# Pairwise bilinear interaction of 32 embedding fields feeding a three-layer perceptron

A Trainium2 kernel in raw Bass, and a series of changes to it. Each change is traced through the code, then its result is given.

The batch of 1024 is handled as eight tiles of 128 rows; for each tile Pool gathers 32 embedding fields into one of three `emb` buffers. PE transposes the fields in parts (`turn_part`), DVE copies them to `emb_t`, and PE then forms 32 blocks per tile in three rotating PSUM slots `u_ps`, which DVE multiplies into the `prod_s` or `prod_t` ring. The 16 straight blocks are summed by ScalarE and DVE, and the 16 turned blocks by PE matmuls with `pick_sb`; the sums of each tile but the last pass through the perceptron while PE works on the next tile. `slot_filled` and `slot_emptied` count slot uses in one fixed order, `gathered` and `first_gathered` report landed rows, and `side_copied`, `mlp_mm`, `picked` and the `summed` counters order the remaining stages.

## The inputs

The reference program's inputs, by name, type and shape:

~~~text
dense_ctx: float32 [1024, 16]
ids: int32 [1024, 32]
tbl_0: float32 [12500, 64]
tbl_1: float32 [125000, 64]
tbl_2: float32 [1000, 64]
tbl_3: float32 [12500, 64]
tbl_4: float32 [12500, 64]
tbl_5: float32 [125000, 64]
tbl_6: float32 [12500, 64]
tbl_7: float32 [125000, 64]
tbl_8: float32 [1000, 64]
tbl_9: float32 [1000, 64]
tbl_10: float32 [1000, 64]
tbl_11: float32 [1000, 64]
tbl_12: float32 [1250, 64]
tbl_13: float32 [1000, 64]
tbl_14: float32 [1250, 64]
tbl_15: float32 [12500, 64]
tbl_16: float32 [1250, 64]
tbl_17: float32 [1000, 64]
tbl_18: float32 [12500, 64]
tbl_19: float32 [1250, 64]
tbl_20: float32 [12500, 64]
tbl_21: float32 [12500, 64]
tbl_22: float32 [1250, 64]
tbl_23: float32 [1000, 64]
tbl_24: float32 [1250, 64]
tbl_25: float32 [1250, 64]
tbl_26: float32 [1000, 64]
tbl_27: float32 [1000, 64]
tbl_28: float32 [1000, 64]
tbl_29: float32 [1000, 64]
tbl_30: float32 [1000, 64]
tbl_31: float32 [1000, 64]
W_top1: float32 [512, 512]
b_top1: float32 [512]
W_top2: float32 [512, 256]
b_top2: float32 [256]
W_top3: float32 [256, 1]
L0_rec_kernel: float32 [64, 496, 64]
~~~

## The kernel

This version passes the check below.

~~~python
from contextlib import ExitStack
import numpy as np
import concourse.bass as bass
from concourse import mybir
F32 = mybir.dt.float32
I32 = mybir.dt.int32
ALU = mybir.AluOpType
ACT = mybir.ActivationFunctionType
AX_X = mybir.AxisListType.X
P = 128
FIELDS = 32
EMBED = 64
BATCH = 1024
DENSE = 16
HID1, HID2 = 512, 256
TILES = BATCH // P
PAIRS = FIELDS * (FIELDS - 1) // 2
HALVES = 2
SLOTS = 8
BANK = SLOTS * EMBED
GROUPS = 4
GROUP = FIELDS // GROUPS
GROUP_PAIRS = GROUP // 2
def full(m, c):
    return [(m, SLOTS * c, SLOTS, 0)]
def ragged(a):
    m, i = GROUP_PAIRS * a, SLOTS * a
    return [(m + 1, i, 3, 0), (m + 2, i, 5, 3)], [(m, i, 1, 0), (m + 3, i, 7, 1)]
def plan_blocks():
    order = ["SS", "TSSTSS", "TSTTSTSTSS", "TSTTSTSTSTSTTT"]
    blocks = []
    for a in range(GROUPS):
        x, y = ragged(a)
        fulls = [full(GROUP_PAIRS * a + d, c) for d in range(GROUP_PAIRS) for c in range(a)]
        group = [*fulls[:2 * a], x, *fulls[2 * a:], y]
        if a == GROUPS - 1:
            group = [*fulls[:2 * a], x, *fulls[2 * a:3 * a], y, *fulls[3 * a:]]
        blocks += zip(group, [kind == "T" for kind in order[a]], strict=True)
    assert all(len(b) == 1 and b[0][2] == SLOTS for b, turned in blocks if turned)
    return blocks
PLAN = plan_blocks()
BLOCKS = [b for b, _ in PLAN]
TURNED = [t for _, t in PLAN]
NB = len(BLOCKS)
NT = sum(TURNED)
NS = NB - NT
T_INDEX = [sum(TURNED[:n]) for n in range(NB)]
S_INDEX = [n - T_INDEX[n] for n in range(NB)]
TURNED_AT = [n for n in range(NB) if TURNED[n]]
FIRST_PARTS = [(0, 4), (4, 6), (6, 8), (8, 10), (10, 12), (12, 14), (14, 16)]
PARTS = [(0, 8), (8, 12), (12, 16)]
def part_of(parts, n):
    return next(p for p, (_, stop) in enumerate(parts) if max(m for m, _, _, _ in BLOCKS[n]) < stop)
LOW = SLOTS // 2
ON_DVE = 4
USLOTS = 3
SRING = 5
TRING = 11
EMBS = 3
AHEAD = 8
FIRST_GATHERS = {16: ("turn", 0, 1), 20: ("turn", 0, 2), 24: ("u", 0, 5), 28: ("turn", 0, 3)}
SECOND_FROM = 8
def places(n):
    out = []
    for half in range(HALVES):
        for m, i0, w, at in BLOCKS[n]:
            out += [(half * SLOTS + at + d, i0 + d, 2 * m + half) for d in range(w) if i0 + d < 2 * m + half]
    return out
def act_slots(n):
    return [s for s, _, _ in places(n) if s < HALVES * SLOTS - ON_DVE]
ACT_COLUMN = [sum(len(act_slots(k)) for k in range(n) if not TURNED[k]) for n in range(NB)]
ON_ACT = sum(len(act_slots(n)) for n in range(NB) if not TURNED[n])
STRAIGHT = ON_ACT + NS * ON_DVE
S_CHUNKS = (STRAIGHT + DENSE) // P
T_CHUNKS = NT * HALVES * SLOTS // P
CHUNKS = S_CHUNKS + T_CHUNKS
QUAD = 32
PICK = T_CHUNKS * P
assert (STRAIGHT + DENSE) % P == 0 and (NT * HALVES * SLOTS) % P == 0 and CHUNKS == 4
def sum_place(b, half, d):
    return d % T_CHUNKS, QUAD * (half * HALVES + d // T_CHUNKS), b
def pair_row(i, j):
    return i * (2 * FIELDS - i - 1) // 2 + j - i - 1
def w1_rows():
    rows = [None] * (T_CHUNKS * P)
    for n in range(NB):
        if TURNED[n]:
            (m, i0, _, _), = BLOCKS[n]
            for half in range(HALVES):
                for d in range(SLOTS):
                    chunk, quad, place = sum_place(T_INDEX[n], half, d // 2)
                    rows[chunk * P + quad + 2 * place + d % 2] = pair_row(i0 + d, 2 * m + half)
    straight = [n for n in range(NB) if not TURNED[n]]
    rows += [pair_row(i, j) for n in straight for s, i, j in places(n) if s in act_slots(n)]
    rows += [pair_row(i, j) for n in straight for s, i, j in places(n) if s not in act_slots(n)]
    return rows + list(range(PAIRS, PAIRS + DENSE))
K_PER_LOAD = 2
K_WITH_PART = [4, 6, 8, 10, 12, 14, 16]
FIRST_TURN_AT = {0: 0, 2: 1, 4: 2, 6: 3, 10: 4, 16: 5, 21: 6}
EARLY_TURN_AT = 27
TURN_AT = {5: 1, 13: 2}
def slot_uses():
    uses = []
    for t in range(TILES):
        for n in range(NB):
            if t == 0 and n in FIRST_TURN_AT:
                uses.append(("turn", 0, FIRST_TURN_AT[n]))
            uses.append(("u", t, n))
            if t > 0 and n in TURN_AT:
                uses.append(("turn", t, TURN_AT[n]))
            if t + 1 < TILES and n == EARLY_TURN_AT:
                uses.append(("turn", t + 1, 0))
    return uses
SLOT_USE = {use: at for at, use in enumerate(slot_uses())}
def used(t, n):
    return SLOT_USE["u", t, n] + 1
def turned(t, n):
    return SLOT_USE["turn", t, part_of(PARTS if t else FIRST_PARTS, n)] + 1
assert all(turned(t, n) < used(t, n) for t in range(TILES) for n in range(NB))
PORTION = NT // 4
LATE_SPREAD_AT, HIDDEN1_AT, LATE_HIDDEN1_AT, HIDDEN2_AT, SUMS_AT, LATE_SUMS_AT, SPREAD_AT = 5, 9, 13, 18, 23, 27, 31
LAST_SPREAD_AT = 29
STEPS = 3
LOGIT = CHUNKS - 1
def build(nc, ids, tables, k_pairs, dense, w1, b1, w2, b2, w3, ident, pick, out):
    with ExitStack() as ctx:
        def sb(name, shape, dt=F32):
            return ctx.enter_context(nc.sbuf_tensor(name, shape, dt))
        def sem(name):
            return ctx.enter_context(nc.semaphore(name))
        k_sb = sb("k_sb", [P, NB * BANK])
        emb = [sb(f"emb{u}", [P, FIELDS * EMBED]) for u in range(EMBS)]
        emb_t = [sb(f"emb_t{u}", [P, FIELDS // 2, P]) for u in range(2)]
        prod_s = [sb(f"prod_s{s}", [P, HALVES * BANK]) for s in range(SRING)]
        prod_t = [sb(f"prod_t{s}", [P, HALVES * BANK]) for s in range(TRING)]
        h0 = [sb(f"h0_{t}", [P, STRAIGHT + DENSE]) for t in range(TILES)]
        h0_t = sb("h0_t", [P, CHUNKS, P])
        h1_t = sb("h1_t", [P, 4, P])
        h2_t = sb("h2_t", [P, 2, P])
        y_row = sb("y_row", [1, BATCH])
        w1_sb = sb("w1_sb", [P, 4, HID1])
        w2_sb = sb("w2_sb", [P, 4, HID2])
        w3_sb = sb("w3_sb", [P, 2])
        b1_sb = sb("b1_sb", [P, 4])
        b2_sb = sb("b2_sb", [P, 2])
        id_sb = sb("id_sb", [P, P])
        pick_sb = sb("pick_sb", [P, 62])
        ids_sb = sb("ids_sb", [P, TILES, FIELDS], I32)
        u_ps = [ctx.enter_context(nc.psum_tensor(f"u_ps{s}", [P, HALVES * BANK], F32)) for s in range(USLOTS)]
        side_ps = ctx.enter_context(nc.psum_tensor("side_ps", [P, 4, P], F32))
        acc_ps = ctx.enter_context(nc.psum_tensor("acc_ps", [P, 2, 2 * P], F32))
        first_ids_loaded = sem("first_ids_loaded")
        ids_loaded = sem("ids_loaded")
        id_loaded = sem("id_loaded")
        pick_loaded = sem("pick_loaded")
        weights_loaded = sem("weights_loaded")
        dense_loaded = sem("dense_loaded")
        first_gathered = [sem(f"first_gathered{p}") for p in range(len(FIRST_PARTS))]
        gathered = [[sem(f"gathered{b}_{p}") for p in range(len(PARTS))] for b in range(EMBS)]
        k_loaded = [sem(f"k_loaded{c}") for c in range(NB // K_PER_LOAD)]
        slot_filled = sem("slot_filled")
        slot_emptied = sem("slot_emptied")
        summed_v = sem("summed_v")
        summed_a = sem("summed_a")
        acc_copied = sem("acc_copied")
        picked = sem("picked")
        mlp_mm = sem("mlp_mm")
        logit_mm = sem("logit_mm")
        side_copied = sem("side_copied")
        last_turned = sem("last_turned")
        last_copied = sem("last_copied")
        last_h1_mm = sem("last_h1_mm")
        last_h1_a = sem("last_h1_a")
        last_h1_v = sem("last_h1_v")
        last_h2_mm = sem("last_h2_mm")
        last_h2_a = sem("last_h2_a")
        last_h2_v = sem("last_h2_v")
        y_copied = sem("y_copied")
        stored = sem("stored")
        last = TILES - 1
        h1_ps = [u_ps[SLOT_USE["u", last, n] % USLOTS][:, half * BANK:half * BANK + P]
                 for n in (NB - 3, NB - 2) for half in range(2)]
        h2_ps = [u_ps[SLOT_USE["u", last, NB - 1] % USLOTS][:, half * BANK:half * BANK + P] for half in range(2)]
        spread_ps = acc_ps[:, (last + 1) % 2].rearrange("p (c b) -> p c b", c=S_CHUNKS)
        block = ctx.enter_context(nc.Block())
        @block.gpsimd
        def _(pool):
            pool.wait_ge(first_ids_loaded, 16)
            for t in range(TILES):
                if t == 1:
                    pool.wait_ge(ids_loaded, 16)
                for f in range(FIELDS):
                    parts = PARTS if t else FIRST_PARTS
                    part = next(p for p, (_, stop) in enumerate(parts) if f < 2 * stop)
                    arrived = gathered[t % EMBS][part] if t else first_gathered[part]
                    since = SECOND_FROM + f // 2 if t == 1 else (t - 1) * NB + f - AHEAD
                    if t > 0:
                        pool.wait_ge(slot_emptied, used(since // NB, since % NB))
                    elif f in FIRST_GATHERS:
                        pool.wait_ge(slot_emptied, SLOT_USE[FIRST_GATHERS[f]] + 1)
                    nc.gpsimd.indirect_dma_start(
                        emb[t % EMBS][:, f * EMBED:(f + 1) * EMBED], None, tables[f],
                        bass.IndirectOffsetOnAxis(ap=ids_sb[:, t, f:f + 1], axis=0),
                    ).then_inc(arrived, 16)
        @block.sync
        def _(sp):
            by_tile = ids.rearrange("(t p) f -> p t f", p=P)
            sp.dma_start(ids_sb[:, 0], by_tile[:, 0]).then_inc(first_ids_loaded, 16)
            sp.dma_start(id_sb[:], ident).then_inc(id_loaded, 16)
            sp.dma_start(ids_sb[:, 1:], by_tile[:, 1:]).then_inc(ids_loaded, 16)
            c = 0
            for p, stop in enumerate(K_WITH_PART):
                while c < stop:
                    if c == 1 or (c > 1 and c == K_WITH_PART[p - 1]):
                        first, last = FIRST_PARTS[p]
                        sp.wait_ge(first_gathered[p], 16 * 2 * (last - first))
                    cols = slice(c * K_PER_LOAD * BANK, (c + 1) * K_PER_LOAD * BANK)
                    sp.dma_start(k_sb[:, cols], k_pairs[:, cols]).then_inc(k_loaded[c], 16)
                    c += 1
            sp.dma_start(pick_sb[:], pick).then_inc(pick_loaded, 16)
            for t in range(TILES):
                sp.dma_start(h0[t][:, STRAIGHT:], dense[bass.ts(t, P), :]).then_inc(dense_loaded, 16)
            sp.dma_start(w1_sb[:], w1.rearrange("(c p) n -> p c n", p=P)).then_inc(weights_loaded, 16)
            sp.dma_start(w2_sb[:], w2.rearrange("(c p) n -> p c n", p=P)).then_inc(weights_loaded, 16)
            sp.dma_start(w3_sb[:], w3).then_inc(weights_loaded, 16)
            sp.dma_start(b1_sb[:], b1).then_inc(weights_loaded, 16)
            sp.dma_start(b2_sb[:], b2).then_inc(weights_loaded, 16)
            for t in range(TILES):
                sp.wait_ge(y_copied, t + 1)
                sp.dma_start(out[:, bass.ts(t, P)], y_row[:, bass.ts(t, P)]).then_inc(stored, 16)
            sp.wait_ge(stored, 16 * TILES)
        @block.scalar
        def _(act):
            def sum_block(t, n):
                act.wait_ge(slot_emptied, used(t, n))
                product = prod_s[(t * NS + S_INDEX[n]) % SRING]
                for at, s in enumerate(act_slots(n)):
                    slot = product[:, s * EMBED:(s + 1) * EMBED]
                    column = ACT_COLUMN[n] + at
                    done = nc.scalar.activation(slot, slot, ACT.Copy, accum_out=acc_ps[:, t % 2, column:column + 1])
                done.then_inc(summed_a, 1)
            def copy_acc(t):
                act.wait_ge(summed_a, (t + 1) * NS)
                nc.scalar.activation(h0[t][:, :ON_ACT], acc_ps[:, t % 2, :ON_ACT], ACT.Copy).then_inc(acc_copied, 1)
            def copy_spread(t):
                act.wait_ge(mlp_mm, 3 * t + 1)
                nc.scalar.activation(h0_t[:], side_ps[:], ACT.Copy).then_inc(side_copied, 1)
            def hidden1(t):
                act.wait_ge(mlp_mm, 3 * t + 2)
                for m in range(4):
                    done = nc.scalar.activation(h1_t[:, m], side_ps[:, m], ACT.Relu, bias=b1_sb[:, m:m + 1])
                done.then_inc(side_copied, 1)
            def hidden2(t):
                act.wait_ge(mlp_mm, 3 * t + 3)
                for m in range(2):
                    done = nc.scalar.activation(h2_t[:, m], side_ps[:, m], ACT.Relu, bias=b2_sb[:, m:m + 1])
                done.then_inc(side_copied, 1)
            def copy_logit(t):
                act.wait_ge(logit_mm, t + 1)
                if t + 1 < TILES:
                    act.wait_ge(picked, (t + 1) * NT + PORTION)
                nc.scalar.activation(y_row[:, bass.ts(t, P)], side_ps[0:1, LOGIT], ACT.Copy).then_inc(y_copied, 1)
            for t in range(TILES):
                if t == 1:
                    act.wait_ge(weights_loaded, 80)
                for n in range(NB):
                    if not TURNED[n]:
                        sum_block(t, n)
                    if t > 0 and n == 0:
                        copy_acc(t - 1)
                    if t > 0 and n == LATE_SPREAD_AT:
                        copy_spread(t - 1)
                    if t > 0 and n == LATE_HIDDEN1_AT:
                        hidden1(t - 1)
                    if t > 0 and n == HIDDEN2_AT:
                        hidden2(t - 1)
                    if t > 0 and n == SUMS_AT:
                        copy_logit(t - 1)
            copy_acc(last)
            act.wait_ge(last_turned, 1)
            nc.scalar.activation(h0_t[:, T_CHUNKS:], spread_ps, ACT.Copy).then_inc(last_copied, 1)
            act.wait_ge(picked, TILES * NT)
            nc.scalar.activation(h0_t[:, :T_CHUNKS], side_ps[:, :T_CHUNKS], ACT.Copy).then_inc(last_copied, 1)
            for m in (0, 2):
                act.wait_ge(last_h1_mm, m + 1)
                nc.scalar.activation(h1_t[:, m], h1_ps[m], ACT.Relu, bias=b1_sb[:, m:m + 1]).then_inc(last_h1_a, 1)
            act.wait_ge(last_h2_mm, 1)
            nc.scalar.activation(h2_t[:, 0], h2_ps[0], ACT.Relu, bias=b2_sb[:, 0:1]).then_inc(last_h2_a, 1)
            copy_logit(last)
        @block.vector
        def _(dve):
            def copy_turned(t, part):
                at = SLOT_USE["turn", t, part]
                dve.wait_ge(slot_filled, at + 1)
                first, last = FIRST_PARTS[part] if t == 0 else PARTS[part]
                turned_half = u_ps[at % USLOTS][:].rearrange("p (h m b) -> p m h b", h=HALVES, b=P // 2)
                nc.vector.tensor_copy(emb_t[t % 2][:, first:last, :].rearrange("p m (h b) -> p m h b", h=HALVES),
                                      turned_half[:, :last - first]).then_inc(slot_emptied, 1)
            def multiply(t, n):
                at = SLOT_USE["u", t, n]
                dve.wait_ge(slot_filled, at + 1)
                u = u_ps[at % USLOTS][:].rearrange("p (h x) -> p h x", h=HALVES)
                if TURNED[n]:
                    at = t * NT + T_INDEX[n]
                    if at >= TRING:
                        dve.wait_ge(picked, at - TRING + 1)
                    (_, i0, _, _), = BLOCKS[n]
                    low = emb_t[t % 2][:, i0 // 2:i0 // 2 + LOW, :].rearrange("p k b -> p (k b)")
                    done = nc.vector.tensor_tensor(
                        prod_t[at % TRING][:].rearrange("p (h x) -> p h x", h=HALVES), u,
                        low.unsqueeze(1).to_broadcast([P, HALVES, BANK]), ALU.mult)
                else:
                    at = t * NS + S_INDEX[n]
                    if at >= SRING:
                        dve.wait_ge(summed_a, at - SRING + 1)
                        dve.wait_ge(summed_v, at - SRING + 1)
                    product = prod_s[at % SRING][:].rearrange("p (h x) -> p h x", h=HALVES)
                    for _, i0, w, s in BLOCKS[n]:
                        cols = slice(s * EMBED, (s + w) * EMBED)
                        low = emb[t % EMBS][:, i0 * EMBED:(i0 + w) * EMBED]
                        done = nc.vector.tensor_tensor(
                            product[:, :, cols], u[:, :, cols],
                            low.unsqueeze(1).to_broadcast([P, HALVES, w * EMBED]), ALU.mult)
                done.then_inc(slot_emptied, 1)
            def sum_block(t, n):
                dve.wait_ge(slot_emptied, used(t, n))
                product = prod_s[(t * NS + S_INDEX[n]) % SRING]
                cols = slice((HALVES * SLOTS - ON_DVE) * EMBED, HALVES * SLOTS * EMBED)
                column = ON_ACT + S_INDEX[n] * ON_DVE
                nc.vector.tensor_reduce(h0[t][:, column:column + ON_DVE],
                                        product[:, cols].rearrange("p (n e) -> p n e", e=EMBED), AX_X, ALU.add,
                                        ).then_inc(summed_v, 1)
            for t in range(TILES):
                for n in range(NB):
                    if t == 0 and n in FIRST_TURN_AT:
                        copy_turned(0, FIRST_TURN_AT[n])
                    multiply(t, n)
                    if t > 0 and n in TURN_AT:
                        copy_turned(t, TURN_AT[n])
                    if t + 1 < TILES and n == EARLY_TURN_AT:
                        copy_turned(t + 1, 0)
                    if n > 0 and not TURNED[n - 1]:
                        sum_block(t, n - 1)
                if not TURNED[NB - 1]:
                    sum_block(t, NB - 1)
            dve.wait_ge(weights_loaded, 80)
            for m in (1, 3):
                dve.wait_ge(last_h1_mm, m + 1)
                nc.vector.tensor_scalar(h1_t[:, m], h1_ps[m], b1_sb[:, m:m + 1], 0.0, ALU.add, ALU.max,
                                        ).then_inc(last_h1_v, 1)
            dve.wait_ge(last_h2_mm, 2)
            nc.vector.tensor_scalar(h2_t[:, 1], h2_ps[1], b2_sb[:, 1:2], 0.0, ALU.add, ALU.max).then_inc(last_h2_v, 1)
        @block.tensor
        def _(pe):
            def slot_free(at):
                if at >= USLOTS:
                    pe.wait_ge(slot_emptied, at - USLOTS + 1)
                return u_ps[at % USLOTS]
            def turn_part(t, part):
                if t == 0:
                    first, stop = FIRST_PARTS[part]
                    pe.wait_ge(first_gathered[part], 16 * 2 * (stop - first))
                else:
                    first, stop = PARTS[part]
                    fills = t // EMBS if t % EMBS == 0 else t // EMBS + 1
                    pe.wait_ge(gathered[t % EMBS][part], 16 * 2 * (stop - first) * fills)
                u = slot_free(SLOT_USE["turn", t, part])
                for m in range(first, stop):
                    for half in range(HALVES):
                        rows = slice(half * P // 2, (half + 1) * P // 2)
                        at = half * BANK + (m - first) * P // 2
                        done = nc.tensor.transpose(u[:, at:at + P // 2],
                                                   emb[t % EMBS][rows, 2 * m * EMBED:(2 * m + 2) * EMBED],
                                                   id_sb[rows, rows])
                done.then_inc(slot_filled, 1)
            def block_u(t, n):
                pe.wait_ge(slot_emptied, turned(t, n))
                u = slot_free(SLOT_USE["u", t, n])
                if t == 0:
                    pe.wait_ge(k_loaded[n // K_PER_LOAD], 16)
                for m, _, w, s in BLOCKS[n]:
                    if TURNED[n]:
                        for d in range(LOW):
                            for half in range(HALVES):
                                rows = slice(half * EMBED, (half + 1) * EMBED)
                                done = nc.tensor.matmul(
                                    u[:, half * BANK + d * P:half * BANK + (d + 1) * P],
                                    k_sb[rows, n * BANK + d * P:n * BANK + (d + 1) * P],
                                    emb_t[t % 2][rows, m], start=True, stop=True)
                        continue
                    for half in range(HALVES):
                        rows = slice(half * EMBED, (half + 1) * EMBED)
                        done = nc.tensor.matmul(
                            u[:, half * BANK + s * EMBED:half * BANK + (s + w) * EMBED],
                            emb_t[t % 2][rows, m],
                            k_sb[rows, n * BANK + s * EMBED:n * BANK + (s + w) * EMBED], start=True, stop=True)
                done.then_inc(slot_filled, 1)
            def pick_sums(t, first, stop):
                for b in range(first, stop):
                    at = t * NT + b
                    pe.wait_ge(slot_emptied, used(t, TURNED_AT[b]))
                    for half in range(HALVES):
                        for d in range(0, LOW, T_CHUNKS):
                            _, quad, place = sum_place(b, half, d)
                            cols = slice(half * BANK + d * P, half * BANK + d * P + PICK)
                            done = nc.tensor.matmul(
                                side_ps[quad:quad + QUAD, :T_CHUNKS].rearrange("p c b -> p (c b)"),
                                pick_sb[:, 30 - 2 * place:62 - 2 * place], prod_t[at % TRING][:, cols],
                                start=(b == 0), stop=(b == NT - 1))
                    done.then_inc(picked, 1)
            def sums(t):
                if t > 0:
                    logit(t - 1)
                pick_sums(t, 0, PORTION)
            def late_sums(t):
                if t > 0:
                    pe.wait_ge(y_copied, t)
                pick_sums(t, PORTION, 2 * PORTION)
            def late_spread(t):
                pick_sums(t, 3 * PORTION, NT)
                spread_straight(t, side_ps[:, T_CHUNKS:]).then_inc(mlp_mm, 1)
            def spread_straight(t, to):
                pe.wait_ge(summed_v, (t + 1) * NS)
                pe.wait_ge(acc_copied, t + 1)
                for c in range(S_CHUNKS):
                    done = nc.tensor.transpose(to[:, c], h0[t][:, c * P:(c + 1) * P], id_sb[:])
                return done
            def hidden1(t, portion):
                if portion == 0:
                    pe.wait_ge(side_copied, STEPS * t + 1)
                for m in range(2 * portion, 2 * portion + 2):
                    for c in range(4):
                        done = nc.tensor.matmul(side_ps[:, m], w1_sb[:, c, m * P:(m + 1) * P], h0_t[:, c],
                                                start=(c == 0), stop=(c == 3))
                if portion == 1:
                    done.then_inc(mlp_mm, 1)
            def hidden2(t):
                pe.wait_ge(side_copied, STEPS * t + 2)
                for m in range(2):
                    for c in range(4):
                        done = nc.tensor.matmul(side_ps[:, m], w2_sb[:, c, m * P:(m + 1) * P], h1_t[:, c],
                                                start=(c == 0), stop=(c == 3))
                done.then_inc(mlp_mm, 1)
            def logit(t):
                pe.wait_ge(side_copied, STEPS * t + 3)
                logit_sums().then_inc(logit_mm, 1)
            def logit_sums():
                for c in range(2):
                    done = nc.tensor.matmul(side_ps[0:1, LOGIT], w3_sb[:, c:c + 1], h2_t[:, c],
                                            start=(c == 0), stop=(c == 1))
                return done
            def last_hidden1(c):
                pe.wait_ge(slot_emptied, used(last, NB - 2))
                for m in range(4):
                    done = nc.tensor.matmul(h1_ps[m], w1_sb[:, c, m * P:(m + 1) * P], h0_t[:, c],
                                            start=(c == T_CHUNKS), stop=(c == T_CHUNKS - 1))
                    if c == T_CHUNKS - 1:
                        done.then_inc(last_h1_mm, 1)
            def last_hidden2():
                pe.wait_ge(slot_emptied, used(last, NB - 1))
                for c in range(4):
                    if c % 2 == 0:
                        pe.wait_ge(last_h1_a, c // 2 + 1)
                    else:
                        pe.wait_ge(last_h1_v, c // 2 + 1)
                    for m in range(2):
                        done = nc.tensor.matmul(h2_ps[m], w2_sb[:, c, m * P:(m + 1) * P], h1_t[:, c],
                                                start=(c == 0), stop=(c == 3))
                        if c == 3:
                            done.then_inc(last_h2_mm, 1)
            pe.wait_ge(id_loaded, 16)
            for t in range(TILES):
                if t == 1:
                    pe.wait_ge(weights_loaded, 80)
                    pe.wait_ge(dense_loaded, 16 * TILES)
                for n in range(NB):
                    if t == 0 and n in FIRST_TURN_AT:
                        turn_part(0, FIRST_TURN_AT[n])
                    block_u(t, n)
                    if t > 0:
                        if n == LATE_SPREAD_AT:
                            late_spread(t - 1)
                        if n == HIDDEN1_AT:
                            hidden1(t - 1, 0)
                        if n == LATE_HIDDEN1_AT:
                            hidden1(t - 1, 1)
                        if n == HIDDEN2_AT:
                            hidden2(t - 1)
                        if n in TURN_AT:
                            turn_part(t, TURN_AT[n])
                    if n == SUMS_AT:
                        if t == 0:
                            pe.wait_ge(pick_loaded, 16)
                        sums(t)
                    if n == LATE_SUMS_AT:
                        late_sums(t)
                    if n == EARLY_TURN_AT and t + 1 < TILES:
                        turn_part(t + 1, 0)
                    if n == (SPREAD_AT if t + 1 < TILES else LAST_SPREAD_AT):
                        pick_sums(t, 2 * PORTION, 3 * PORTION)
            pick_sums(last, 3 * PORTION, NT - 1)
            spread_straight(last, spread_ps).then_inc(last_turned, 1)
            pick_sums(last, NT - 1, NT)
            pe.wait_ge(last_copied, 1)
            for c in range(T_CHUNKS, CHUNKS):
                last_hidden1(c)
            pe.wait_ge(last_copied, 2)
            for c in range(T_CHUNKS):
                last_hidden1(c)
            last_hidden2()
            pe.wait_ge(last_h2_a, 1)
            pe.wait_ge(last_h2_v, 1)
            logit_sums().then_inc(logit_mm, 1)
def by_partition(v):
    return np.ascontiguousarray(np.asarray(v).reshape(-1, P).T)
def k_by_block(k):
    order = np.full((HALVES, NB, SLOTS), PAIRS)
    for n in range(NB):
        for s, i, j in places(n):
            order[s // SLOTS, n, s % SLOTS] = pair_row(i, j)
    padded = np.concatenate([k, np.zeros((EMBED, 1, EMBED), k.dtype)], axis=1)
    return np.concatenate([padded[:, order[half].reshape(-1)].reshape(EMBED, -1) for half in range(HALVES)])
def kernel(**inputs):
    import concourse.bacc as bacc
    from concourse.bass_utils import run_bass_kernel_spmd
    pick = np.zeros((P, 62), np.float32)
    pick[:EMBED, 30] = 1
    pick[EMBED:, 31] = 1
    arrays = {
        "ids": np.asarray(inputs["ids"]),
        "k_pairs": np.ascontiguousarray(k_by_block(np.asarray(inputs["L0_rec_kernel"]))),
        "dense": np.asarray(inputs["dense_ctx"]),
        "w1": np.asarray(inputs["W_top1"])[w1_rows()],
        "b1": by_partition(inputs["b_top1"]),
        "w2": np.asarray(inputs["W_top2"]),
        "b2": by_partition(inputs["b_top2"]),
        "w3": by_partition(inputs["W_top3"]),
        "ident": np.eye(P, dtype=np.float32),
        "pick": pick,
    }
    for f in range(FIELDS):
        arrays[f"tbl_{f}"] = np.asarray(inputs[f"tbl_{f}"])
    nc = bacc.Bacc("TRN2", target_bir_lowering=False, num_devices=1)
    ap = {n: nc.dram_tensor(n, a.shape, mybir.dt.from_np(a.dtype), kind="ExternalInput").ap()
          for n, a in arrays.items()}
    out = nc.dram_tensor("out", (1, BATCH), F32, kind="ExternalOutput").ap()
    build(nc, ap["ids"], [ap[f"tbl_{f}"] for f in range(FIELDS)], ap["k_pairs"], ap["dense"],
          ap["w1"], ap["b1"], ap["w2"], ap["b2"], ap["w3"], ap["ident"], ap["pick"], out)
    r = run_bass_kernel_spmd(nc, [arrays], core_ids=[0])
    return r.results[0]["out"].reshape(BATCH, 1)
~~~

## The check

Each version is built for the chip and then run in the instruction-level simulator with its race detector on. The run must end, and the outputs must be finite and agree with the reference within bounds. A version can fail by a data race (a PSUM bank conflict among them), a semaphore race, a deadlock, NaN or inf, wrong values, a read of memory that it has not written, or a refusal by the build. The simulator fills memory that was never written with NaN and refuses most reads of bytes that still belong to an earlier tile.

## Change 1, to the kernel above

~~~diff
--- before.py
+++ after.py
@@ -57,9 +57,9 @@
 SRING = 5
 TRING = 11
 EMBS = 3
-AHEAD = 8
-FIRST_GATHERS = {16: ("turn", 0, 1), 20: ("turn", 0, 2), 24: ("u", 0, 5), 28: ("turn", 0, 3)}
-SECOND_FROM = 8
+BEHIND = 6
+FIRST_GATHERS = {16: ("turn", 0, 1), 18: ("u", 0, 2), 20: ("turn", 0, 2), 23: ("u", 0, 4), 24: ("u", 0, 5),
+                 27: ("turn", 0, 3), 29: ("u", 0, 6), 31: ("u", 0, 7)}
 def places(n):
     out = []
     for half in range(HALVES):
@@ -193,7 +193,7 @@
                     parts = PARTS if t else FIRST_PARTS
                     part = next(p for p, (_, stop) in enumerate(parts) if f < 2 * stop)
                     arrived = gathered[t % EMBS][part] if t else first_gathered[part]
-                    since = SECOND_FROM + f // 2 if t == 1 else (t - 1) * NB + f - AHEAD
+                    since = (t - 1) * NB + f + BEHIND
                     if t > 0:
                         pool.wait_ge(slot_emptied, used(since // NB, since % NB))
                     elif f in FIRST_GATHERS:
~~~

The change makes each gather of a later tile wait on `slot_emptied` for the block `BEHIND` places past its own index, and lists eight pacing points in `FIRST_GATHERS`. Two things are to be checked: whether every block a gather waits for can be emptied without that gather's own data, and whether the first tile's gathers can all issue before the `turn_part` calls and `k_sb` loads that wait on `first_gathered`.

With `NB` = 32, `since = (t - 1) * NB + f + BEHIND` names block f + 6 of tile t - 1 for f up to 25, and blocks 0 to 5 of tile t for f = 26 to 31. Blocks 0 to 7 use pairs m below 8, so they need only part 0, fields 0 to 15. Those gathers wait for blocks 6 to 21 of tile t - 1, and `turn_part(t, 0)` stands after block 27 there. Part 1 waits for blocks 22 to 29 and is turned after block 5 of tile t. Part 2 waits up to block 5 and is turned after block 13. Every turn stands on PE behind the blocks its gathers need.

In tile 0, fields 0 to 15 have no pacing wait, and the last entry of `FIRST_GATHERS` is `("u", 0, 7)`. Part 3, turned before block 6, waits only for turn 1 and block 2. Parts 4 to 6 are turned before blocks 10, 16 and 21. Blocks 0 to 7 use `k_sb` chunks 0 to 3, gated on nothing beyond `first_gathered[0]`. Chunk 8 is the first gated on paced fields, so no circle forms.

Verdict: it passes the check.

Result: the version passed the check.

## Change 2, on top of change 1

~~~diff
--- before.py
+++ after.py
@@ -58,6 +58,7 @@
 TRING = 11
 EMBS = 3
 BEHIND = 6
+OWED = 2
 FIRST_GATHERS = {16: ("turn", 0, 1), 18: ("u", 0, 2), 20: ("turn", 0, 2), 23: ("u", 0, 4), 24: ("u", 0, 5),
                  27: ("turn", 0, 3), 29: ("u", 0, 6), 31: ("u", 0, 7)}
 def places(n):
@@ -158,6 +159,7 @@
         first_gathered = [sem(f"first_gathered{p}") for p in range(len(FIRST_PARTS))]
         gathered = [[sem(f"gathered{b}_{p}") for p in range(len(PARTS))] for b in range(EMBS)]
         k_loaded = [sem(f"k_loaded{c}") for c in range(NB // K_PER_LOAD)]
+        issued = sem("issued")
         slot_filled = sem("slot_filled")
         slot_emptied = sem("slot_emptied")
         summed_v = sem("summed_v")
@@ -202,6 +204,8 @@
                         emb[t % EMBS][:, f * EMBED:(f + 1) * EMBED], None, tables[f],
                         bass.IndirectOffsetOnAxis(ap=ids_sb[:, t, f:f + 1], axis=0),
                     ).then_inc(arrived, 16)
+                    if t > 0:
+                        pool.nop().then_inc(issued, 1)
         @block.sync
         def _(sp):
             by_tile = ids.rearrange("(t p) f -> p t f", p=P)
@@ -374,6 +378,9 @@
                                                    id_sb[rows, rows])
                 done.then_inc(slot_filled, 1)
             def block_u(t, n):
+                due = t * NB + n - OWED - BEHIND
+                if 0 <= due < (TILES - 1) * FIELDS:
+                    pe.wait_ge(issued, due + 1)
                 pe.wait_ge(slot_emptied, turned(t, n))
                 u = slot_free(SLOT_USE["u", t, n])
                 if t == 0:
~~~

The change has Pool increment a new semaphore `issued` with a `nop` after each later-tile gather, and has `block_u` wait on it for the gather `OWED + BEHIND` blocks back. Two things are to be checked: whether the gather each `block_u` waits for depends only on blocks that PE has already filled, and whether nothing reads an `issued` count as proof that gathered rows are in `emb`.

Later-tile gather g, numbered 0 to 223, waits for global block g + 6. For global block B, `due` is B - 8, so `block_u` needs gather B - 8 issued and therefore block B - 2 emptied. PE has already queued blocks through B - 1. DVE's multiply of B - 2 also needs ring space: the turned block 30, index 14, needs 16t + 4 picks, and `sums(t)` behind block 23 supplies exactly those; block 31 needs one more, from `late_sums(t)` behind block 27; straight blocks need sums five straight blocks back. The first wait is at block 8 of tile 0. Pool must first pass gather 31 of tile 0, which waits for block 7, already filled. Each wait is met from work ahead of it.

The increment sits on `pool.nop()`, and the Trainium skill's PSUM page says a nop's increment is no completion signal. The only wait on `issued` is in `block_u`, whose matmuls read `emb_t` and `k_sb`. Reads of `emb` start in `turn_part`, behind full `gathered` counts such as 16 * 2 * 8 = 256 per fill, put there by the gathers themselves. DVE's reads of `emb` follow through `slot_filled`.

Verdict: it passes the check.

Result: the version passed the check.

## Change 3, on top of change 1

~~~diff
--- before.py
+++ after.py
@@ -58,6 +58,7 @@
 TRING = 11
 EMBS = 3
 BEHIND = 6
+LANDED = 4
 FIRST_GATHERS = {16: ("turn", 0, 1), 18: ("u", 0, 2), 20: ("turn", 0, 2), 23: ("u", 0, 4), 24: ("u", 0, 5),
                  27: ("turn", 0, 3), 29: ("u", 0, 6), 31: ("u", 0, 7)}
 def places(n):
@@ -373,7 +374,16 @@
                                                    emb[t % EMBS][rows, 2 * m * EMBED:(2 * m + 2) * EMBED],
                                                    id_sb[rows, rows])
                 done.then_inc(slot_filled, 1)
+            def keep_pace(t, n):
+                g = t * NB + n - LANDED - BEHIND + FIELDS
+                to, f = g // FIELDS, g % FIELDS
+                if 0 < to < TILES:
+                    part = next(p for p, (_, stop) in enumerate(PARTS) if f < 2 * stop)
+                    first, stop = PARTS[part]
+                    fills = to // EMBS - (to % EMBS == 0)
+                    pe.wait_ge(gathered[to % EMBS][part], 16 * (2 * (stop - first) * fills + f - 2 * first + 1))
             def block_u(t, n):
+                keep_pace(t, n)
                 pe.wait_ge(slot_emptied, turned(t, n))
                 u = slot_free(SLOT_USE["u", t, n])
                 if t == 0:
~~~

The change adds `keep_pace`, which makes `block_u` wait on a `gathered` semaphore for a count reached partway through a part's gathers. Two things are to be checked: whether each count waited for is determined by completed gathers while others in flight increment the same semaphore, and whether every gather so awaited depends only on blocks that PE has already filled.

`keep_pace` computes `g = t * NB + n - LANDED - BEHIND + FIELDS`, which is t * 32 + n + 22. In tile 0 it first reaches 32 at n = 10, giving `to` = 1, f = 0, part 0 and `fills` = 0. PE then waits for `gathered[1][0]` to reach 16 * (0 + 0 + 1) = 16.

Part 0 has 16 gathers, each adding 16 to that one semaphore. Gathers 0 to 3 of tile 1 wait only for blocks 6 to 9, all filled before block 10, and Pool's loop issues the next gather without waiting for the previous one to land. All four can be in flight, worth 64. The Trainium skill's DMA page says that early engine completions of a later DMA can fill the count of an earlier one. A count of 16 therefore names no particular gather, and the race detector refuses the wait.

The second place holds: the awaited gather needs block B - 4, while PE has filled through B - 1. On a chip the early pass would do no harm, because `turn_part` still waits for the whole part, 256 here, before reading `emb`.

Verdict: it fails with a semaphore race.

Result: the version failed with a semaphore race.

~~~text
SemaphoreRace: PE (I-4143) waits for semaphore $116 gathered1_0 >= 16, which can be met by Pool (I-161) (incremented it to 16) and also by Pool (I-173) (incremented it to 64): on hardware the wait may pass after either.
~~~

## Change 4, on top of change 2

~~~diff
--- before.py
+++ after.py
@@ -378,9 +378,6 @@
                                                    id_sb[rows, rows])
                 done.then_inc(slot_filled, 1)
             def block_u(t, n):
-                due = t * NB + n - OWED - BEHIND
-                if 0 <= due < (TILES - 1) * FIELDS:
-                    pe.wait_ge(issued, due + 1)
                 pe.wait_ge(slot_emptied, turned(t, n))
                 u = slot_free(SLOT_USE["u", t, n])
                 if t == 0:
~~~

The change removes the wait on `issued` from `block_u` and leaves Pool's `nop` increments of that semaphore after each later-tile gather. Two things are to be checked: whether `issued` may be incremented throughout the run with no engine waiting on it, and whether the waits on `slot_emptied` and `gathered` alone order every write and read of the `emb` buffers.

Pool executes `pool.nop().then_inc(issued, 1)` once per gather of tiles 1 to 7, so `issued` climbs from 0 to 7 * 32 = 224. Pool is its only writer, and the deleted lines held its only wait. No value of it is compared now, so it can neither park an engine nor be met by the wrong increment. The nop touches no memory.

Gather (t, f) writes `emb[t % EMBS]`, last read by tile t - 3. It waits for `slot_emptied` to cover block (t - 1) * 32 + f + 6, which follows every use of tile t - 3. DVE alone increments that count, once per `copy_turned` or `multiply`, on a strict FIFO queue; each `copy_turned` itself waited for PE's transposes. The old rows are finished with.

For fresh rows, `turn_part` waits for the whole part: 256 per fill for part 0 and 128 for parts 1 and 2. A straight `multiply` waits for `slot_filled`, which PE raises for that block only after those turns. Both directions are ordered without `issued`.

Verdict: it passes the check.

Result: the version passed the check.

## Change 5, on top of change 2

~~~diff
--- before.py
+++ after.py
@@ -58,7 +58,7 @@
 TRING = 11
 EMBS = 3
 BEHIND = 6
-OWED = 2
+OWED = 5
 FIRST_GATHERS = {16: ("turn", 0, 1), 18: ("u", 0, 2), 20: ("turn", 0, 2), 23: ("u", 0, 4), 24: ("u", 0, 5),
                  27: ("turn", 0, 3), 29: ("u", 0, 6), 31: ("u", 0, 7)}
 def places(n):
~~~

The change raises `OWED` from 2 to 5, so that `block_u` waits on `issued` for a gather three places earlier than before. Two things are to be checked: whether each `issued` count waited for comes from a gather whose own `slot_emptied` wait is met by blocks already filled, and whether the reads of `emb` remain ordered after the gathers by `gathered` under the looser pace.

With `OWED` = 5, `due` is B - 11 for global block B, and gather B - 11 waits for block B - 5. Before reaching block B, PE passed `slot_free` for block B - 1, which waits until the slot use three earlier is emptied. That use is block B - 4 or later, so block B - 5 is already emptied and Pool's wait is already met. The first wait falls at block 11 of tile 0. Pool must have passed gather 31 of tile 0, which needs a count of 12; block 10, at slot use 15, already demanded 13. The last awaited gather, 223, is checked at block 10 of tile 7, so all counts up to 224 are reached.

The looser pace lets PE run three blocks further ahead of Pool. `turn_part` still waits for complete parts on `gathered`, 256 per fill for part 0 and 128 for parts 1 and 2, before it transposes from `emb`. DVE's straight multiplies follow through `slot_filled`. Overwrites of tile t - 3 still wait for a block of tile t - 1 or later.

Verdict: it passes the check.

Result: the version passed the check.

## Change 6, to the kernel above

~~~diff
--- before.py
+++ after.py
@@ -427,7 +427,7 @@
                 return done
             def hidden1(t, portion):
                 if portion == 0:
-                    pe.wait_ge(side_copied, STEPS * t + 1)
+                    pe.wait_ge(side_copied, STEPS * t + 2)
                 for m in range(2 * portion, 2 * portion + 2):
                     for c in range(4):
                         done = nc.tensor.matmul(side_ps[:, m], w1_sb[:, c, m * P:(m + 1) * P], h0_t[:, c],
@@ -435,14 +435,14 @@
                 if portion == 1:
                     done.then_inc(mlp_mm, 1)
             def hidden2(t):
-                pe.wait_ge(side_copied, STEPS * t + 2)
+                pe.wait_ge(side_copied, STEPS * t + 3)
                 for m in range(2):
                     for c in range(4):
                         done = nc.tensor.matmul(side_ps[:, m], w2_sb[:, c, m * P:(m + 1) * P], h1_t[:, c],
                                                 start=(c == 0), stop=(c == 3))
                 done.then_inc(mlp_mm, 1)
             def logit(t):
-                pe.wait_ge(side_copied, STEPS * t + 3)
+                pe.wait_ge(side_copied, STEPS * t + 4)
                 logit_sums().then_inc(logit_mm, 1)
             def logit_sums():
                 for c in range(2):
~~~

The change raises by one the `side_copied` count that PE waits for in `hidden1`, `hidden2` and `logit`. Two things are to be checked: whether each of these counts can be reached by ScalarE copies that do not depend on the matmuls behind the wait, and whether each count covers the copy that fills the `h0_t`, `h1_t` or `h2_t` those matmuls read.

`side_copied` gets three increments from ScalarE for each tile but the last: `copy_spread`, `hidden1` and `hidden2`. In tile 1, PE runs `late_spread(0)` after block 5, which raises `mlp_mm` to 1; ScalarE's `copy_spread(0)` then brings `side_copied` to 1. After block 9, PE's `hidden1(0, 0)` now waits for 2. That second increment is ScalarE's `hidden1(0)`, which waits for `mlp_mm` 2, and PE raises this only at the end of `hidden1(0, 1)`, behind its own wait.

ScalarE does not even get that far. PE has filled through block 9, slot use 50, so `slot_filled` stands at 51. DVE empties those and waits for 52. ScalarE's `sum_block(1, 12)` precedes its `hidden1(0)` and needs `slot_emptied` 54. PE waits on ScalarE, ScalarE on DVE, and DVE on PE.

The second place holds: count 1 already covers the copy into `h0_t`, and the larger counts include each needed copy. `hidden2` and `logit` carry the same excess, but stand after blocks 18 and 23, so `hidden1` stops PE first.

Verdict: it deadlocks.

Result: the version deadlocked.

~~~text
DeadlockException: Deadlock detected!
simulate(): machine quiescent with 50 timeline(s) still parked — deadlock:
  core 0 I-1093: parked on SemWait { wait: SyncWait { sync_type: semaphore, id: 155, ant_name: Some("y_copied"), wait_mode: sem_ge_imm, wait_value: Some(1), wait_reg: None }, receive_overhead_ns: 0 }
  core 0 I-1392: parked on DeviceAcquire { device: Engine { engine: Activation, component: WAIT_STAGE }, role: OTHER, parts: DeviceParts { mask: 65535, mode: 0 } }
  core 0 I-1392: parked on SemWait { wait: SyncWait { sync_type: semaphore, id: 139, ant_name: Some("slot_emptied"), wait_mode: sem_ge_imm, wait_value: Some(54), wait_reg: None }, receive_overhead_ns: 8 }
  core 0 I-1393: parked on DeviceAcquire { device: Engine { engine: Activation, component: WAIT_STAGE }, role: OTHER, parts: DeviceParts { mask: 65535, mode: 0 } }
[cut]
~~~
